# Moving the attention-probability transpose from TensorE to a scaled fp16 hi/lo DMA transpose, with deeper projection lookahead and repacked SBUF pools

A Trainium2 kernel in Tile, reviewed for correctness before it was run.

## The reference

~~~python
import numpy as np
import jax
import jax.numpy as jnp
def _softmax(x, axis=-1):
    return jax.nn.softmax(x, axis=axis)
def _gelu(x):
    return jax.nn.gelu(x, approximate=True)
def _silu(x):
    return jax.nn.silu(x)
def _sigmoid(x):
    return jax.nn.sigmoid(x)
def _layernorm(x, axis=-1, eps=1e-05):
    m = jnp.mean(x, axis=axis, keepdims=True)
    v = jnp.var(x, axis=axis, keepdims=True)
    return (x - m) / jnp.sqrt(v + eps)
def _scatter_add(tgt, idx, src, axis=0):
    return tgt.at[idx].add(src)
def _segment_sum(src, seg, n):
    return jax.ops.segment_sum(src, seg, n)
kernel_name = 'mk_decoder_preln_d1_seqx_r8_2d640b'
def setup_inputs(seed: int=0):
    np.random.seed(seed)
    _w = jnp.asarray
    def _rec_inputs():
        import jax
        import jax.numpy as jnp
        _rk = jax.random.key(seed)
        x = 0.0001212 + 1 * jax.random.normal(jax.random.fold_in(_rk, 1), (8, 128, 512), jnp.float32)
        _lenS = 128 - jax.random.randint(jax.random.fold_in(_rk, 7), (8,), 0, max(1, 128 // 4) + 1, jnp.int32)
        _lenS2 = 128 - jax.random.randint(jax.random.fold_in(_rk, 8), (8,), 0, max(1, 128 // 4) + 1, jnp.int32)
        _ctx_4096P = jax.random.normal(jax.random.fold_in(_rk, 11), (8, 16, 512), jnp.float32)
        _ctx_4096c = jax.random.dirichlet(jax.random.fold_in(_rk, 511), 0.3 * jnp.ones((16,), jnp.float32), (8, 128))
        _ctx_4096t = jnp.einsum('bsk,bkd->bsd', _ctx_4096c, _ctx_4096P)
        _ctx_4096t = _ctx_4096t * jax.lax.rsqrt(jnp.mean(jnp.square(_ctx_4096t)) + 1e-12) * 0.953939
        ctx_4096 = -0.000125008 + 0.999885 * (_ctx_4096t + 0.3 * jax.random.normal(jax.random.fold_in(_rk, 611), (8, 128, 512), jnp.float32))
        return (x, ctx_4096)
    x, ctx_4096 = _rec_inputs()
    def _L0_attn_setup():
        import jax, jax.numpy as jnp
        import numpy as np
        NUM_HEADS = 32
        NUM_KV_HEADS = 8
        HEAD_DIM = 128
        key = jax.random.key(seed)
        ks = jax.random.split(key, 5)
        B, S, H = (2, 256, 512)
        Dq = NUM_HEADS * HEAD_DIM
        Dkv = NUM_KV_HEADS * HEAD_DIM
        return {'hidden_states': jax.random.normal(ks[0], (B, S, H), jnp.float32), 'w_q': jax.random.normal(ks[1], (H, Dq), jnp.float32) * 0.02, 'w_k': jax.random.normal(ks[2], (H, Dkv), jnp.float32) * 0.02, 'w_v': jax.random.normal(ks[3], (H, Dkv), jnp.float32) * 0.02, 'w_o': jax.random.normal(ks[4], (Dq, H), jnp.float32) * 0.02}
    _L0_attn_all = _L0_attn_setup()
    _L0_attn_in = {k: v for k, v in _L0_attn_all.items() if k in ('w_q', 'w_k', 'w_v', 'w_o')}
    del _L0_attn_all
    def _L0_xattn_setup():
        import jax, jax.numpy as jnp
        import numpy as np
        N, C, S = (16, 64, 512)
        rng = jax.random.key(seed)
        k1, k2, k3 = jax.random.split(rng, 3)
        return {'key': jax.random.normal(k1, (N, C, S), dtype=jnp.float32), 'value': jax.random.normal(k2, (N, C, S), dtype=jnp.float32), 'query': jax.random.normal(k3, (N, C, S), dtype=jnp.float32)}
    _L0_xattn_all = _L0_xattn_setup()
    _L0_xattn_in = {k: v for k, v in _L0_xattn_all.items() if k in ()}
    del _L0_xattn_all
    def _L0_ffn_setup():
        import jax, jax.numpy as jnp
        import numpy as np
        HIDDEN = 512
        INTER = 1376
        GROUPSIZE = 128
        PACK = 8
        def dequant_gptq(qweight, scales, zeros, groupsize):
            K = qweight.shape[0] * PACK
            N = qweight.shape[1]
            k = jnp.arange(K)
            q = qweight[k // PACK, :] >> (k % PACK * 4)[:, None] & 15
            n = jnp.arange(N)
            z = zeros[:, n // PACK] >> (n % PACK * 4)[None, :] & 15
            s = scales.astype(jnp.float32)
            zp = (z.astype(jnp.float32) + 1.0) * s
            g = k // groupsize
            return q.astype(jnp.float32) * s[g] - zp[g]
        key = jax.random.key(seed)
        ks = jax.random.split(key, 11)
        imax = 2147483647
        G_h = HIDDEN // GROUPSIZE
        G_i = (INTER + GROUPSIZE - 1) // GROUPSIZE
        x = (jax.random.normal(ks[0], (2, 256, HIDDEN), dtype=jnp.float32) * 0.5).astype(jnp.float16)
        return {'x': x, 'gate_qweight': jax.random.randint(ks[1], (HIDDEN // PACK, INTER), 0, imax, dtype=jnp.int32), 'gate_scales': (jax.random.uniform(ks[2], (G_h, INTER), dtype=jnp.float32) * 0.01 + 0.001).astype(jnp.float16), 'gate_zeros': jax.random.randint(ks[3], (G_h, INTER // PACK), 0, imax, dtype=jnp.int32), 'up_qweight': jax.random.randint(ks[4], (HIDDEN // PACK, INTER), 0, imax, dtype=jnp.int32), 'up_scales': (jax.random.uniform(ks[5], (G_h, INTER), dtype=jnp.float32) * 0.01 + 0.001).astype(jnp.float16), 'up_zeros': jax.random.randint(ks[6], (G_h, INTER // PACK), 0, imax, dtype=jnp.int32), 'down_qweight': jax.random.randint(ks[7], (INTER // PACK, HIDDEN), 0, imax, dtype=jnp.int32), 'down_scales': (jax.random.uniform(ks[8], (G_i, HIDDEN), dtype=jnp.float32) * 0.01 + 0.001).astype(jnp.float16), 'down_zeros': jax.random.randint(ks[9], (G_i, HIDDEN // PACK), 0, imax, dtype=jnp.int32)}
    _L0_ffn_all = _L0_ffn_setup()
    _L0_ffn_in = {k: v for k, v in _L0_ffn_all.items() if k in ('gate_qweight', 'gate_scales', 'gate_zeros', 'up_qweight', 'up_scales', 'up_zeros', 'down_qweight', 'down_scales', 'down_zeros')}
    del _L0_ffn_all
    return {'x': x, 'ctx_4096': ctx_4096, 'L0_attn_w_q': _L0_attn_in['w_q'], 'L0_attn_w_k': _L0_attn_in['w_k'], 'L0_attn_w_v': _L0_attn_in['w_v'], 'L0_attn_w_o': _L0_attn_in['w_o'], 'L0_ffn_gate_qweight': _L0_ffn_in['gate_qweight'], 'L0_ffn_gate_scales': _L0_ffn_in['gate_scales'], 'L0_ffn_gate_zeros': _L0_ffn_in['gate_zeros'], 'L0_ffn_up_qweight': _L0_ffn_in['up_qweight'], 'L0_ffn_up_scales': _L0_ffn_in['up_scales'], 'L0_ffn_up_zeros': _L0_ffn_in['up_zeros'], 'L0_ffn_down_qweight': _L0_ffn_in['down_qweight'], 'L0_ffn_down_scales': _L0_ffn_in['down_scales'], 'L0_ffn_down_zeros': _L0_ffn_in['down_zeros']}
def reference(x, ctx_4096, L0_attn_w_q, L0_attn_w_k, L0_attn_w_v, L0_attn_w_o, L0_ffn_gate_qweight, L0_ffn_gate_scales, L0_ffn_gate_zeros, L0_ffn_up_qweight, L0_ffn_up_scales, L0_ffn_up_zeros, L0_ffn_down_qweight, L0_ffn_down_scales, L0_ffn_down_zeros):
    import jax
    import jax.numpy as jnp
    def _L0_attn_ref(hidden_states, w_q, w_k, w_v, w_o):
        import jax, jax.numpy as jnp
        import numpy as np
        NUM_HEADS = 32
        NUM_KV_HEADS = 8
        HEAD_DIM = 128
        B, S, _ = hidden_states.shape
        Hq, Hkv, D = (NUM_HEADS, NUM_KV_HEADS, HEAD_DIM)
        g = Hq // Hkv
        scale = D ** (-0.5)
        q = (hidden_states @ w_q).reshape(B, S, Hkv, g, D)
        k = (hidden_states @ w_k).reshape(B, S, Hkv, D)
        v = (hidden_states @ w_v).reshape(B, S, Hkv, D)
        scores = jnp.einsum('bqhgd,bkhd->bhgqk', q, k) * scale
        causal = jnp.tril(jnp.ones((S, S), dtype=bool))
        scores = jnp.where(causal, scores, -jnp.inf)
        probs = jax.nn.softmax(scores.astype(jnp.float32), axis=-1).astype(q.dtype)
        attn = jnp.einsum('bhgqk,bkhd->bqhgd', probs, v)
        attn = attn.reshape(B, S, Hq * D)
        return attn @ w_o
    def _L0_xattn_ref(key, value, query):
        import jax, jax.numpy as jnp
        import numpy as np
        N, C, S = (16, 64, 512)
        KC = key.shape[1]
        sim = jnp.einsum('ncs,nds->ncd', key, query) * KC ** (-0.5)
        sim = jax.nn.softmax(sim, axis=1)
        context = jnp.einsum('ncd,nds->ncs', sim, value)
        return context
    def _L0_ffn_ref(x, gate_qweight, gate_scales, gate_zeros, up_qweight, up_scales, up_zeros, down_qweight, down_scales, down_zeros):
        import jax, jax.numpy as jnp
        import numpy as np
        HIDDEN = 512
        INTER = 1376
        GROUPSIZE = 128
        PACK = 8
        def dequant_gptq(qweight, scales, zeros, groupsize):
            K = qweight.shape[0] * PACK
            N = qweight.shape[1]
            k = jnp.arange(K)
            q = qweight[k // PACK, :] >> (k % PACK * 4)[:, None] & 15
            n = jnp.arange(N)
            z = zeros[:, n // PACK] >> (n % PACK * 4)[None, :] & 15
            s = scales.astype(jnp.float32)
            zp = (z.astype(jnp.float32) + 1.0) * s
            g = k // groupsize
            return q.astype(jnp.float32) * s[g] - zp[g]
        B, S, H = x.shape
        x2 = x.reshape(-1, H).astype(jnp.float32)
        Wg = dequant_gptq(gate_qweight, gate_scales, gate_zeros, GROUPSIZE)
        Wu = dequant_gptq(up_qweight, up_scales, up_zeros, GROUPSIZE)
        Wd = dequant_gptq(down_qweight, down_scales, down_zeros, GROUPSIZE)
        gate = x2 @ Wg
        up = x2 @ Wu
        inter = gate * jax.nn.sigmoid(gate) * up
        out = (inter @ Wd).astype(jnp.float16)
        return out.reshape(B, S, H)
    x = x + _L0_attn_ref(_layernorm(x, axis=-1), L0_attn_w_q, L0_attn_w_k, L0_attn_w_v, L0_attn_w_o)
    x = x + _L0_xattn_ref(ctx_4096, ctx_4096, _layernorm(x, axis=-1))
    x = x + _L0_ffn_ref(_layernorm(x, axis=-1), L0_ffn_gate_qweight, L0_ffn_gate_scales, L0_ffn_gate_zeros, L0_ffn_up_qweight, L0_ffn_up_scales, L0_ffn_up_zeros, L0_ffn_down_qweight, L0_ffn_down_scales, L0_ffn_down_zeros)
    return x
_drawn_inputs = setup_inputs
def setup_inputs(seed=0):
    import zlib
    import numpy as np
    out = dict(_drawn_inputs(seed))
    spreads = {}
    factors = {}
    for name, (base, spread) in spreads.items():
        noise = np.random.default_rng([zlib.crc32(name.encode()), seed]).standard_normal(out[name].shape)
        drawn = base * np.exp(spread * noise) if base else spread * noise
        out[name] = jnp.asarray(drawn.astype(out[name].dtype))
    for name, factor in factors.items():
        out[name] = (out[name] * factor).astype(out[name].dtype)
    return out
~~~

## The kernel before

This version passed the check below.

~~~python
from contextlib import ExitStack
import concourse.bass as bass
import concourse.tile as tile
from concourse import mybir
from concourse.masks import make_identity
from concourse._compat import with_exitstack
F32 = mybir.dt.float32
F32R = mybir.dt.float32r
F16 = mybir.dt.float16
BF16 = mybir.dt.bfloat16
I32 = mybir.dt.int32
I8 = mybir.dt.int8
AF = mybir.ActivationFunctionType
ALU = mybir.AluOpType
PSUM = bass.MemoryType.PSUM
P = 128
B = 8
H = 512
KT = 4
NG = 8
GH = 4
NH = 32
HB = 4
TH = 512
INTER = 1376
NFT = 11
EPS = 1e-5
SCALE = 128 ** -0.5
BIG = 3.0e38
NEG = -1.0e37
TINY = 1.0e-20
NF_POOL = {"g": (0, 1, 2, 3, 4, 9, 10), "u": (0, 1, 2, 3, 4)}
@with_exitstack
def tile_decoder(
    ctx: ExitStack,
    tc: tile.TileContext,
    x: bass.AP,
    cx: bass.AP,
    wq: bass.AP,
    wk: bass.AP,
    wv: bass.AP,
    wo: bass.AP,
    gq: bass.AP,
    gs: bass.AP,
    gz: bass.AP,
    uq: bass.AP,
    us: bass.AP,
    uz: bass.AP,
    dq: bass.AP,
    dsc: bass.AP,
    dz: bass.AP,
    out: bass.AP,
):
    nc = tc.nc
    def pool(name, bufs=1, **kw):
        return tc.alloc_tile_pool(name=name, bufs=bufs, **kw)
    const = pool("const")
    xres = pool("xres")
    small = pool("small", 4)
    nqp = pool("nq")
    ident = const.tile([P, P], F32, name="ident")
    make_identity(nc, ident)
    mask = const.tile([P, P], F32, name="mask")
    nc.gpsimd.memset(mask, 0.0)
    nc.gpsimd.affine_select(
        mask, mask, [[-1, P]], ALU.is_ge, NEG, base=0, channel_multiplier=1
    )
    mhalf = const.tile([P, 1], F32, name="mhalf")
    nc.vector.memset(mhalf, -0.5)
    sh = const.tile([P, 1], I32, name="sh")
    nc.gpsimd.iota(sh, [[0, 1]], base=0, channel_multiplier=1)
    nc.vector.tensor_scalar(sh, sh, 7, 2, ALU.bitwise_and, ALU.logical_shift_left)
    xr = [xres.tile([P, H], F32, name=f"xr{b}", tag=f"xr{b}") for b in range(B)]
    def split(hi, lo, src, lo_eng=None):
        a = nc.scalar.copy(hi, src)
        b = (lo_eng or nc.vector).tensor_tensor(lo, src, hi.bitcast(F32), ALU.subtract)
        return a, b
    def issue_after(later, earlier):
        tc.add_manual_dep(
            later.ins,
            earlier.ins.name,
            mybir.DependencyInfo(mybir.DependencyClass.NoSync, mybir.DependencyReason.DATA),
            reason="pace",
        )
    def mm3(ps, parts, start=True, stop=True):
        n = len(parts)
        for i, (lh, ll, rh, rl) in enumerate(parts):
            nc.tensor.matmul(ps, lh, rh, start=start and i == 0, stop=False)
            nc.tensor.matmul(ps, lh, rl, start=False, stop=False)
            nc.tensor.matmul(ps, ll, rh, start=False, stop=stop and i == n - 1)
    def layernorm(dst, src):
        st = small.tile([P, 6], F32, name="st", tag="st")
        mv = small.tile([P, 2], F32, name="mv", tag="mv")
        first = nc.vector.bn_stats(st, src)
        nc.vector.bn_aggr(mv, st)
        rs = small.tile([P, 1], F32, name="rs", tag="rs")
        nc.vector.tensor_scalar(rs, mv[:, 1:2], EPS, None, ALU.add)
        rstd = small.tile([P, 1], F32, name="rstd", tag="rstd")
        power = nc.gpsimd.tensor_tensor(rstd, rs, mhalf, ALU.pow)
        last = nc.vector.tensor_scalar(
            dst, src, mv[:, 0:1], rstd, ALU.subtract, ALU.mult
        )
        return first, power, last
    psum = pool("psum", space=PSUM)
    BANKS = {"j": 2, "s": 2, "t": 1, "a": 1, "o": 2}
    def bank(tag, shape, name):
        return psum.tile(shape, F32, name=name, tag=tag, bufs=BANKS[tag])
    wop = pool("wo", 8)
    work = pool("work", 2)
    vp = pool("v", 8)
    kp = pool("k", 2)
    qp = pool("q", 6)
    rawp = pool("raw", 3)
    hp = pool("hT", side="right")
    wqp = pool("wq", 5, side="right")
    wkp = pool("wk", 1, side="right")
    wvp = pool("wv", 1, side="right")
    deqp = pool("deq", 1, side="right")
    hT = [
        [hp.tile([P, KT, TH], F32R, name=f"hT{p}{h}", tag=f"hT{p}{h}") for h in range(2)]
        for p in "hl"
    ]
    def prep(wpool, shape, src, name, fetched=None):
        raw = fetched or fetch(shape, src)
        hi = wpool.tile(shape, F32R, name=name + "h", tag=name + "h")
        lo = wpool.tile(shape, F32R, name=name + "l", tag=name + "l")
        return (hi, lo), split(hi, lo, raw, nc.gpsimd)
    def fetch(shape, src):
        raw = rawp.tile(shape, F32, name="raw", tag="raw")
        nc.sync.dma_start(raw, src)
        return raw
    wq_t, wk_t, wv_t, wo_t = {}, {}, {}, {}
    q_t, k_t, v_t = {}, {}, {}
    def cols(w, h):
        return w[:, h * P : (h + 1) * P].rearrange("(kt p) d -> p kt d", p=P)
    def prep_wq(h, fetched=None):
        wq_t[h], ins = prep(wqp, [P, KT, P], cols(wq, h), "wq", fetched)
        return ins
    def prep_wk(g, fetched=None):
        wk_t[g], ins = prep(wkp, [P, KT, P], cols(wk, g), "wk", fetched)
        return ins
    def prep_wv(pr, i):
        wv_t[pr, i], _ = prep(
            wvp,
            [P, 2, 2 * P],
            wv[i * 2 * P : (i + 1) * 2 * P, pr * 2 * P : (pr + 1) * 2 * P].rearrange(
                "(kt p) d -> p kt d", p=P
            ),
            f"wv{i}",
        )
    def prep_wo(h):
        wo_t[h], _ = prep(wop, [P, H], wo[h * P : (h + 1) * P, :], "wo")
    def transpose4(src, tag):
        ps = bank(tag, [P, KT, P], "ps_x")
        for k in range(KT):
            nc.tensor.transpose(ps[:, k, :], src[:, k * P : (k + 1) * P], ident)
        return ps
    def load_h(b, tag="s"):
        half, bb = divmod(b, HB)
        h1 = work.tile([P, H], F32, name="h1", tag=tag)
        ln = layernorm(h1, xr[b])
        ps = transpose4(h1, "o")
        cs = slice(bb * P, (bb + 1) * P)
        return ln + split(hT[0][half][:, :, cs], hT[1][half][:, :, cs], ps)
    def proj(ps, w, half, cs):
        wh, wl = w
        mm3(
            ps,
            [
                (wh[:, k, :], wl[:, k, :], hT[0][half][:, k, cs], hT[1][half][:, k, cs])
                for k in range(KT)
            ],
        )
    def proj_q(g, half, j, pieces=(slice(0, TH),)):
        ps = bank("j", [P, TH], "ps_q")
        qh = qp.tile([P, TH], F32R, name="qh", tag="qh")
        ql = qp.tile([P, TH], F32R, name="ql", tag="ql")
        q_t[g, half, j] = qh, ql
        for cs in pieces:
            proj(ps[:, cs], wq_t[g * GH + j], half, cs)
            split(qh[:, cs], ql[:, cs], ps[:, cs])
            yield
    def proj_k(g, half, pieces=((0, HB),)):
        ps = bank("j", [P, HB, P], "ps_k")
        k2 = kp.tile([P, HB, 2, P], F32R, name="k2", tag="k2")
        k_t[g, half] = k2
        for b0, b1 in pieces:
            cs = slice(b0 * P, b1 * P)
            proj(ps[:, b0:b1, :].rearrange("p b t -> p (b t)"), wk_t[g], half, cs)
            split(k2[:, b0:b1, 0, :], k2[:, b0:b1, 1, :], ps[:, b0:b1, :])
            yield
    def proj_v(pr, b):
        half, bb = divmod(b, HB)
        cs = slice(bb * P, (bb + 1) * P)
        ps = bank("j", [P, 2 * P], "ps_v")
        parts = []
        for k in range(KT):
            wh, wl = wv_t[pr, k // 2]
            parts.append(
                (
                    hT[0][half][:, k, cs],
                    hT[1][half][:, k, cs],
                    wh[:, k % 2, :],
                    wl[:, k % 2, :],
                )
            )
        mm3(ps, parts)
        vh = vp.tile([P, 2 * P], F32R, name="vh", tag="vh")
        vl = vp.tile([P, 2 * P], F32R, name="vl", tag="vl")
        split(vh, vl, ps)
        v_t[pr, b] = vh, vl
    def softmax_rows(s, psums, nheads, masked, mul_eng):
        negm = small.tile([P, nheads], F32, name="negm", tag="negm")
        sums = small.tile([P, nheads], F32, name="sums", tag="sums")
        rec = small.tile([P, nheads], F32, name="rec", tag="rec")
        j = 0
        for ps in psums:
            n = ps.shape[1]
            if masked:
                nc.vector.tensor_tensor(
                    s[:, j : j + n, :],
                    ps[:, :, P : 2 * P],
                    mask.unsqueeze(1).to_broadcast([P, n, P]),
                    ALU.add,
                )
            else:
                nc.scalar.copy(s[:, j : j + n, :], ps[:, :, P : 2 * P])
            for i in range(n):
                nc.vector.tensor_tensor_reduce(
                    s[:, j + i, :],
                    ps[:, i, 0:P],
                    s[:, j + i, :],
                    -SCALE,
                    BIG,
                    ALU.add,
                    ALU.min,
                    negm[:, j + i : j + i + 1],
                )
            j += n
        for i in range(nheads):
            nc.scalar.activation(
                s[:, i, :],
                s[:, i, :],
                AF.Exp,
                bias=negm[:, i : i + 1],
                scale=-1.0,
                accum_out=sums[:, i : i + 1],
            )
        nc.vector.reciprocal(rec, sums)
        mul_eng.tensor_tensor(
            s, s, rec.unsqueeze(2).to_broadcast([P, nheads, P]), ALU.mult
        )
    def run(gen):
        for _ in gen:
            pass
    st_p = {}
    st_t = {}
    st_a = {}
    def att_s(g, b):
        half, bb = divmod(b, HB)
        k2 = k_t[g, half]
        cs = slice(bb * P, (bb + 1) * P)
        pss = []
        for jp in range(2):
            ps = bank("s", [P, 2, 2 * P], "ps_sc")
            for i in range(2):
                qh, ql = q_t[g, half, 2 * jp + i]
                rhs = k2[:, bb, :, :].rearrange("p a t -> p (a t)")
                nc.tensor.matmul(ps[:, i, :], qh[:, cs], rhs, start=True, stop=False)
                nc.tensor.matmul(ps[:, i, :], ql[:, cs], rhs, start=False, stop=True)
            pss.append(ps)
        s = work.tile([P, GH, P], F32, name="s", tag="s")
        softmax_rows(s, pss, GH, True, nc.gpsimd)
        st_p[g, b] = s
    def att_t(g, b):
        pr = st_p.pop((g, b))
        ps = bank("t", [P, GH, P], "ps_pt")
        for j in range(GH):
            nc.tensor.transpose(ps[:, j, :], pr[:, j, :], ident)
        th = work.tile([P, GH * P], F32R, name="th", tag="th")
        tl = work.tile([P, GH * P], F32R, name="tl", tag="tl")
        split(th, tl, ps.rearrange("p a t -> p (a t)"))
        st_t[g, b] = th, tl
    def att_v(g, b):
        th, tl = st_t.pop((g, b))
        vh, vl = v_t[g // 2, b]
        cs = slice((g % 2) * P, (g % 2 + 1) * P)
        ps = bank("a", [P, GH * P], "ps_at")
        mm3(ps, [(vh[:, cs], vl[:, cs], th, tl)])
        ah = work.tile([P, GH * P], F32R, name="ah", tag="ah")
        al = work.tile([P, GH * P], F32R, name="al", tag="al")
        split(ah, al, ps)
        st_a[g, b] = ah, al
    def att_o(g, b):
        ah, al = st_a.pop((g, b))
        ps = bank("o", [P, H], "ps_o")
        parts = []
        for j in range(GH):
            wh, wl = wo_t[g * GH + j]
            js = slice(j * P, (j + 1) * P)
            parts.append((ah[:, js], al[:, js], wh, wl))
        mm3(ps, parts)
        return nc.vector.tensor_tensor(xr[b], ps, xr[b], ALU.add)
    n8 = {
        "g": nqp.tile([P, KT, INTER], I8, name="n8g"),
        "u": nqp.tile([P, KT, INTER], I8, name="n8u"),
        "d": nqp.tile([P, NFT, H], I8, name="n8d"),
    }
    quant = {
        "g": (gq, gz, gs, KT, INTER),
        "u": (uq, uz, us, KT, INTER),
        "d": (dq, dz, dsc, NFT, H),
    }
    sT = {}
    rT = {}
    def col_scales(m, after):
        _, _, src, ngr, n = quant[m]
        nt = (n + P - 1) // P
        sT[m] = nqp.tile([P, nt, ngr], F32, name="sT" + m)
        nc.gpsimd.memset(sT[m], 1.0)
        ps = bank("j", [P, nt, ngr], "ps_st")
        for c0 in range(0, n, H):
            cw = min(n - c0, H)
            s16 = deqp.tile([P, 2 * H], F16, name="s16", tag="qr", bufs=2)
            nc.sync.dma_start(s16[:ngr, :cw], src[:, c0 : c0 + cw])
            s32 = deqp.tile([P, H], F32, name="s32", tag="qr", bufs=2)
            issue_after(nc.vector.tensor_copy(s32[:ngr, :cw], s16[:ngr, :cw]), after)
            for k in range(0, cw, P):
                w = min(P, cw - k)
                nc.tensor.transpose(
                    ps[:w, (c0 + k) // P, :], s32[:ngr, k : k + w], ident[:ngr, :ngr]
                )
        full = n // P
        nc.scalar.copy(sT[m][:, :full, :], ps[:, :full, :])
        if full < nt:
            w = n - full * P
            nc.scalar.copy(sT[m][:w, full, :], ps[:w, full, :])
        rT[m] = nqp.tile([P, nt, ngr], F32, name="rT" + m)
        nc.vector.tensor_scalar(rT[m], sT[m], 0.0, TINY, ALU.is_equal, ALU.mult)
        nc.vector.tensor_tensor(sT[m], sT[m], rT[m], ALU.add)
        nc.vector.reciprocal(rT[m], sT[m])
        nc.vector.tensor_tensor(
            rT[m][:, :, : ngr - 1], sT[m][:, :, : ngr - 1], rT[m][:, :, 1:], ALU.mult
        )
    def dequant(m, g, c0, c1, after):
        qsrc, zsrc, _, _, _ = quant[m]
        n = c1 - c0
        rows = min(16, qsrc.shape[0] - g * 16)
        p = rows * 8
        qr = deqp.tile([P, H], I32, name="qr", tag="qr", bufs=2)
        nc.sync.dma_start(
            qr[:p, :n],
            qsrc[g * 16 : g * 16 + rows, c0:c1]
            .rearrange("r n -> r () n")
            .to_broadcast([rows, 8, n]),
        )
        zw = deqp.tile([P, H // 8], I32, name="zw", tag="zw", bufs=2)
        nc.sync.dma_start(
            zw[:p, : n // 8],
            zsrc[g : g + 1, c0 // 8 : c1 // 8].to_broadcast([p, n // 8]),
        )
        zi = deqp.tile([P, H // 8, 8], I32, name="zi", tag="zi", bufs=1)
        for e in range(8):
            ins = nc.vector.tensor_scalar(
                zi[:p, : n // 8, e],
                zw[:p, : n // 8],
                4 * e,
                15,
                ALU.logical_shift_right,
                ALU.bitwise_and,
            )
            issue_after(ins, after)
        qi = deqp.tile([P, H], I32, name="qi", tag="qi", bufs=1)
        nc.vector.tensor_scalar(
            qi[:p, :n], qr[:p, :n], sh[:p], 15, ALU.logical_shift_right, ALU.bitwise_and
        )
        nc.vector.scalar_tensor_tensor(
            n8[m][:p, g, c0:c1],
            qi[:p, :n],
            -1.0,
            zi[:p, : n // 8, :].rearrange("p a e -> p (a e)"),
            ALU.add,
            ALU.subtract,
        )
    chunks = []
    for m in "gud":
        _, _, _, ngr, n = quant[m]
        for g in range(ngr):
            for c0 in range(0, n, H):
                chunks.append((m, g, c0, min(n, c0 + H)))
    def load_x(b):
        nc.sync.dma_start(xr[b], x[b])
    load_x(0)
    load_x(1)
    raw_k = fetch([P, KT, P], cols(wk, 0))
    load_x(2)
    load_x(3)
    raw_q = fetch([P, KT, P], cols(wq, 0))
    kgen = proj_k(0, 0, ((0, 2), (2, 4)))
    qgen = proj_q(0, 0, 0, (slice(0, 2 * P), slice(2 * P, 4 * P)))
    ln0 = load_h(0, "s")
    ln1 = load_h(1, "th")
    prep_wk(0, raw_k)
    next(kgen)
    ln2 = load_h(2, "ah")
    ln3 = load_h(3, "tl")
    issue_after(ln2[0], ln1[2])
    issue_after(ln2[2], ln1[4])
    issue_after(ln3[2], ln1[4])
    hi, lo = prep_wq(0, raw_q)
    issue_after(hi, ln1[3])
    issue_after(lo, ln3[1])
    next(qgen)
    next(kgen)
    next(qgen)
    warm = const.tile([P, TH], BF16, name="warm")
    nc.vector.memset(warm, 0.0)
    ps = bank("a", [P, TH], "ps_w")
    for _ in range(12):
        nc.tensor.matmul(ps, warm[:, :P], warm, start=True, stop=True)
    for j in range(1, GH):
        prep_wq(j)
    prep_wv(0, 0)
    prep_wv(0, 1)
    for j in range(1, GH):
        run(proj_q(0, 0, j))
    for b in range(HB, B):
        load_x(b)
    for b in range(HB):
        proj_v(0, b)
    for b in range(HB, B):
        ln = load_h(b)
        issue_after(ln[0], ln3[4])
    for j in range(GH):
        prep_wo(j)
    fl = {}
    xt = {"x": "j", "s": "j", "o": "j"}
    def x0(b):
        c = xa.tile([P, H], F32, name="c", tag="c")
        nc.sync.dma_start(c, cx[b])
        ch = xa.tile([P, H], F32R, name="ch", tag="ch")
        cl = xa.tile([P, H], F32R, name="cl", tag="cl")
        split(ch, cl, c, nc.gpsimd)
        psc = transpose4(c, xt["x"])
        c2 = xa.tile([P, KT, 2, P], F32R, name="c2", tag="c2", bufs=1)
        split(c2[:, :, 0, :], c2[:, :, 1, :], psc)
        fl["c", b] = ch, cl, c2
    def xA(b):
        h2 = xa.tile([P, H], F32, name="h2", tag="h", bufs=1)
        layernorm(h2, xr[b])
        psq = transpose4(h2, xt["x"])
        qh = xa.tile([P, KT, P], F32R, name="xqh", tag="xqh")
        ql = xa.tile([P, KT, P], F32R, name="xql", tag="xql", bufs=1)
        split(qh, ql, psq)
        fl["q", b] = qh, ql
    def xB(b):
        ch, cl, c2 = fl["c", b]
        qh, ql = fl.pop(("q", b))
        pss = bank(xt["s"], [P, 1, 2 * P], "ps_xs")
        for k in range(KT):
            rhs = c2[:, k, :, :].rearrange("p a t -> p (a t)")
            nc.tensor.matmul(pss[:, 0, :], qh[:, k, :], rhs, start=k == 0, stop=False)
            nc.tensor.matmul(pss[:, 0, :], ql[:, k, :], rhs, start=False, stop=k == KT - 1)
        s = xa.tile([P, 1, P], F32, name="xs", tag="xs")
        softmax_rows(s, [pss], 1, False, nc.vector)
        ph = xa.tile([P, P], F32R, name="xph", tag="xph")
        pl_ = xa.tile([P, P], F32R, name="xpl", tag="xpl")
        split(ph, pl_, s[:, 0, :])
        fl["p", b] = ph, pl_
    def xC(b):
        ch, cl, c2 = fl.pop(("c", b))
        ph, pl_ = fl.pop(("p", b))
        pso = bank(xt["o"], [P, H], "ps_xo")
        mm3(pso, [(ph, pl_, ch, cl)])
        nc.vector.tensor_tensor(xr[b], pso, xr[b], ALU.add)
    units = [(g, h) for g in range(NG - 2) for h in range(2)]
    units += [(NG - 2, 0), (NG - 1, 0), (NG - 2, 1), (NG - 1, 1)]
    steps = [(g, h * HB + bb) for g, h in units for bb in range(HB)]
    XATT = len(steps) - 2 * HB
    def projects_v(u):
        return u < len(units) and units[u][0] % 2 == 0
    free = [
        i for i in range(8, XATT) if not (projects_v(i // HB + 1) and i % HB in (1, 2))
    ]
    chunk_steps = free[: len(chunks)]
    assert len(chunk_steps) == len(chunks)
    x_steps = {
        1: lambda: (x0(0), xA(0)),
        2: lambda: (xB(0), x0(1), xA(1)),
        3: lambda: (xC(0), xB(1), x0(2), xA(2)),
        4: lambda: (xC(1), xB(2), x0(3), xA(3)),
        5: lambda: (xC(2), xB(3), h3_load(0), h3_load(1)),
        6: lambda: (xC(3), h3_load(2), x0(4)),
        7: lambda: (h3_load(3), xA(4)),
    }
    nf = {}
    def nf_load(m, t):
        w = min(P, INTER - t * P)
        if t < 5:
            nf[m, t] = wqp.tile(
                [P, KT, P], F32R, name="nf", tag={"g": "wqh", "u": "wql"}[m]
            )
        else:
            nf[m, t] = wop.tile(
                [P, KT, P], F32R, name="nf", tag={"g": "woh", "u": "wol"}[m]
            )
        eng = nc.gpsimd.tensor_copy if t in NF_POOL[m] else nc.scalar.copy
        eng(nf[m, t][:, :, :w], n8[m][:, :, t * P : t * P + w])
    h3 = {}
    def h3_load(b, tag="j"):
        half, bb = divmod(b, HB)
        if bb == 0:
            h3[half] = [
                hp.tile([P, KT, TH], F32R, name=f"h3{p}", tag=f"hT{p}{half}") for p in "hl"
            ]
        t = xa.tile([P, H], F32, name="h3", tag="h", bufs=1)
        layernorm(t, xr[b])
        ps = transpose4(t, tag)
        cs = slice(bb * P, (bb + 1) * P)
        split(h3[half][0][:, :, cs], h3[half][1][:, :, cs], ps)
    att_s(0, 0)
    prev = None
    for i, (g, b) in enumerate(steps):
        u, bb = divmod(i, HB)
        half = b // HB
        if i == XATT + 1:
            for pl in (deqp, wvp, wkp):
                pl.release()
            xa = pool("xa", 2, side="right", reuse_waits="tile")
        att_t(g, b)
        def proj_piece():
            if u + 1 == len(units):
                return
            ng, nhalf = units[u + 1]
            if bb == 0:
                run(proj_k(ng, nhalf))
            run(proj_q(ng, nhalf, bb))
            if projects_v(u + 1) and bb in (1, 2):
                for q in range(2):
                    proj_v(ng // 2, nhalf * HB + (bb - 1) * 2 + q)
        last = bb == HB - 1
        if i + 1 < len(steps) and not last:
            att_s(*steps[i + 1])
        if prev is not None:
            paced = att_o(*prev)
        att_v(g, b)
        proj_piece()
        if i + 1 < len(steps) and last:
            att_s(*steps[i + 1])
        if u + 2 < len(units) and units[u + 2][0] != units[u + 1][0]:
            prep_wq(units[u + 2][0] * GH + bb)
            if bb == 1:
                prep_wk(units[u + 2][0])
        if u + 1 < len(units) and units[u + 1][0] != g:
            prep_wo(units[u + 1][0] * GH + bb)
        if g % 2 == 0 and half == 1 and bb >= 2 and g // 2 + 1 < NG // 2:
            prep_wv(g // 2 + 1, bb - 2)
        if 3 <= i < 6:
            col_scales("gud"[i - 3], paced)
        if i in chunk_steps:
            dequant(*chunks[chunk_steps.index(i)], paced)
        if i - XATT in x_steps:
            x_steps[i - XATT]()
        for t in range(9):
            if i == XATT + (t + 1 if t < 5 else t - 1):
                nf_load("g", t)
                nf_load("u", t)
        prev = (g, b)
    att_o(*prev)
    for pl in (rawp, qp, kp, vp, work):
        pl.release()
    fw = pool("fw", reuse_waits="tile")
    fp = pool("fp", 2, reuse_waits="tile")
    ring = ["j", "s", "o"]
    count = [0, 0]
    class Chain:
        def __init__(self, rounds, w, ratios, parts, finish, act=None):
            self.rounds, self.w, self.ratios = rounds, w, ratios
            self.parts, self.finish, self.act = parts, finish, act
        def emit(self, r):
            if r == 0:
                count[0] += 1
                self.ps = bank(ring[count[0] % 3], [P, TH], "ps_c")
            ps = self.ps[: self.w]
            lh, rh, rl = self.parts(r)
            nc.tensor.matmul(ps, lh, rh, start=r == 0, stop=False, skip_group_check=r > 0)
            nc.tensor.matmul(ps, lh, rl, start=False, stop=True, skip_group_check=r > 0)
            if r == self.rounds - 1:
                self.finish(ps)
                return
            sc = self.ratios[: self.w, r : r + 1]
            count[1] += 1
            act = count[1] % 2 if self.act is None or r < 8 else self.act
            if act:
                nc.scalar.activation(ps, ps, AF.Copy, scale=sc)
            else:
                nc.vector.tensor_scalar(ps, ps, sc, None, ALU.mult)
    sg_t = {}
    it_t = {}
    def gate_up(half, t, m):
        w = min(P, INTER - t * P)
        def parts(g):
            hh, hl = h3[half]
            return nf[m, t][:, g, :w], hh[:, g, :], hl[:, g, :]
        def finish(ps):
            sc = sT[m][:w, t, KT - 1 : KT]
            if m == "g":
                sg = fp.tile([P, TH], F32, name="sg", tag="sg")
                nc.scalar.activation(sg[:w], ps, AF.Silu, scale=sc)
                sg_t[half, t] = sg
                return
            sg = sg_t.pop((half, t))
            pr = fp.tile([P, TH], F32, name="pr", tag="pr")
            nc.vector.scalar_tensor_tensor(pr[:w], ps, sc, sg[:w], ALU.mult, ALU.mult)
            ih = fw.tile([P, TH], F32R, name="ih", tag="ih", bufs=NFT)
            il = fw.tile([P, TH], F32R, name="il", tag="il", bufs=NFT)
            split(ih[:w], il[:w], pr[:w], nc.gpsimd if t % 2 or half == 0 else nc.vector)
            it_t[half, t] = ih, il
        return Chain(KT, w, rT[m][:, t, :], parts, finish)
    nd_t = {}
    def down_w(g):
        w = min(P, INTER - g * P)
        nd_t[g] = fw.tile([P, H], F32R, name="nfd", tag="nfd", bufs=NFT)
        for c in range(0, H, H // 2):
            cs = slice(c, c + H // 2)
            nc.gpsimd.tensor_copy(nd_t[g][:w, cs], n8["d"][:w, g, cs])
    def down(half, ct):
        cs = slice(ct * P, (ct + 1) * P)
        def parts(g):
            w = min(P, INTER - g * P)
            ih, il = it_t[half, g]
            return nd_t[g][:w, cs], ih[:w], il[:w]
        def finish(ps):
            o = late[0].tile([P, TH], F32, name="oT", tag="oT", bufs=4)
            sc = sT["d"][:, ct, NFT - 1 : NFT]
            if ct % 2:
                nc.scalar.activation(o, ps, AF.Copy, scale=sc)
            else:
                nc.vector.tensor_scalar(o, ps, sc, None, ALU.mult)
            pt = bank("ta"[ct % 2], [P, HB, P], "ps_f")
            for bb in range(HB):
                nc.tensor.transpose(pt[:, bb, :], o[:, bb * P : (bb + 1) * P], ident)
            o16 = late[0].tile([P, HB, P], F16, name="o16", tag="o16", bufs=2)
            nc.scalar.copy(o16, pt)
            ob = late[0].tile([P, HB, P], F32, name="ob", tag="ob", bufs=2)
            for bb in range(HB):
                b = half * HB + bb
                nc.vector.tensor_tensor(
                    ob[:, bb, :], xr[b][:, cs], o16[:, bb, :], ALU.add
                )
            nc.sync.dma_start(
                out[half * HB : (half + 1) * HB, :, cs].rearrange("b p c -> p b c"), ob
            )
        return Chain(NFT, P, rT["d"][:, ct, :], parts, finish, ct % 2 if half else None)
    xt.update(x="t", s="a", o="a")
    late = []
    def free_xa():
        xa.release()
        late.append(pool("late", side="right", reuse_waits="tile"))
    NC = 2 * NFT
    events = []
    D0, G1 = NC, NC + NFT
    D1 = G1 + NC
    for half, (gs_, ds_) in enumerate([(0, D0), (G1, D1)]):
        for c in range(NC):
            ch = gate_up(half, c // 2, "gu"[c % 2])
            for r in range(KT):
                events.append((gs_ + c + r, 1, c, lambda ch=ch, r=r: ch.emit(r)))
        for ct in range(KT):
            ch = down(half, ct)
            for r in range(NFT):
                st = ct * (0.5 if half else 1)
                events.append((ds_ + st + r, 1, NC + ct, lambda ch=ch, r=r: ch.emit(r)))
    xs = [
        lambda: (xB(4), x0(5), xA(5)),
        lambda: (xC(4), xB(5)),
        lambda: (x0(6), xA(6), h3_load(4, "t")),
        lambda: (xC(5), xB(6)),
        lambda: (x0(7), xA(7), h3_load(5, "t")),
        lambda: (xC(6), xB(7)),
        lambda: (xC(7), h3_load(6, "t")),
        lambda: h3_load(7, "t"),
        free_xa,
    ]
    for k, f in enumerate(xs):
        events.append((3 * k, 0, 1, f))
    for g in range(NFT):
        events.append((8 + g, 2, 0, lambda g=g: down_w(g)))
    for t in range(9, NFT):
        for k, m in enumerate("gu"):
            events.append((6 + 2 * (t - 9) + k, 2, 0, lambda m=m, t=t: nf_load(m, t)))
    for e in sorted(events, key=lambda e: e[:3]):
        e[3]()
    for pl in (late[0], wqp, hp, fp, fw, wop, psum, nqp, small, xres, const):
        pl.release()
_INS = [
    "x",
    "ctx_4096",
    "L0_attn_w_q",
    "L0_attn_w_k",
    "L0_attn_w_v",
    "L0_attn_w_o",
    "L0_ffn_gate_qweight",
    "L0_ffn_gate_scales",
    "L0_ffn_gate_zeros",
    "L0_ffn_up_qweight",
    "L0_ffn_up_scales",
    "L0_ffn_up_zeros",
    "L0_ffn_down_qweight",
    "L0_ffn_down_scales",
    "L0_ffn_down_zeros",
]
_OUTS = [((8, 128, 512), "float32")]
def kernel(**inputs):
    import numpy as _np
    import concourse.bacc as _bacc
    import concourse.tile as _tile
    from concourse import mybir as _mybir
    from concourse.bass_utils import run_bass_kernel_spmd as _run
    nc = _bacc.Bacc(
        "TRN2", target_bir_lowering=False, num_devices=1, dynamic_dma_scratch_size=1024
    )
    arrays, args = {}, []
    for name in _INS:
        a = _np.ascontiguousarray(inputs[name])
        arrays[f"in_{name}_dram"] = a
        args.append(
            nc.dram_tensor(
                f"in_{name}_dram", a.shape, _mybir.dt.from_np(a.dtype), kind="ExternalInput"
            ).ap()
        )
    for i, (shape, dtype) in enumerate(_OUTS):
        dt = _mybir.dt.from_np(_np.dtype(dtype))
        args.append(nc.dram_tensor(f"out_{i}_dram", shape, dt, kind="ExternalOutput").ap())
    with _tile.TileContext(nc, schedule_with_timeline_sim=True) as tc:
        tile_decoder(tc, *args)
    r = _run(nc, [arrays], core_ids=[0])
    got = tuple(r.results[0][f"out_{i}_dram"] for i in range(len(_OUTS)))
    return got[0]
~~~

## The change

The attention loop stops transposing probabilities on TensorE. `att_s` scales them by 2^15, splits them into an fp16 high and low half, and sends both through one `dma_start_transpose`. `att_t` then only rescales the two halves into the F32R operands of the value matmul. Projections are issued one step further ahead so the DMA latency is hidden, and several buffers are reduced or shared to pay for the new tiles and the seventh query slot.

~~~diff
--- before.py
+++ after.py
@@ -28,8 +28,9 @@
 SCALE = 128 ** -0.5
 BIG = 3.0e38
 NEG = -1.0e37
 TINY = 1.0e-20
+PSCALE = 2.0**15
 NF_POOL = {"g": (0, 1, 2, 3, 4, 9, 10), "u": (0, 1, 2, 3, 4)}
 @with_exitstack
 def tile_decoder(
     ctx: ExitStack,
@@ -108,9 +109,9 @@
     wop = pool("wo", 8)
     work = pool("work", 2)
     vp = pool("v", 8)
     kp = pool("k", 2)
-    qp = pool("q", 6)
+    qp = pool("q", 7)
     rawp = pool("raw", 3)
     hp = pool("hT", side="right")
     wqp = pool("wq", 5, side="right")
     wkp = pool("wk", 1, side="right")
@@ -270,26 +271,33 @@
                 nc.tensor.matmul(ps[:, i, :], ql[:, cs], rhs, start=False, stop=True)
             pss.append(ps)
         s = work.tile([P, GH, P], F32, name="s", tag="s")
         softmax_rows(s, pss, GH, True, nc.gpsimd)
-        st_p[g, b] = s
+        rows = s.rearrange("p a t -> p (a t)")
+        pb = work.tile([P, 2, GH * P], F16, name="pb", tag="pb", bufs=1)
+        nc.scalar.activation(pb[:, 0, :], rows, AF.Copy, scale=PSCALE)
+        nc.gpsimd.scalar_tensor_tensor(
+            pb[:, 1, :], rows, PSCALE, pb[:, 0, :], ALU.mult, ALU.subtract
+        )
+        pt = work.tile([P, 2 * GH, P], F16, name="pt", tag="pt")
+        nc.sync.dma_start_transpose(pt, pb.rearrange("p a t -> p (a t)"))
+        st_p[g, b] = pt
     def att_t(g, b):
-        pr = st_p.pop((g, b))
-        ps = bank("t", [P, GH, P], "ps_pt")
-        for j in range(GH):
-            nc.tensor.transpose(ps[:, j, :], pr[:, j, :], ident)
-        th = work.tile([P, GH * P], F32R, name="th", tag="th")
-        tl = work.tile([P, GH * P], F32R, name="tl", tag="tl")
-        split(th, tl, ps.rearrange("p a t -> p (a t)"))
+        pt = st_p.pop((g, b))
+        th = work.tile([P, GH * P], F32R, name="th", tag="th", bufs=1)
+        tl = work.tile([P, GH * P], F32R, name="tl", tag="tl", bufs=1)
+        for k, t in enumerate((th, tl)):
+            half = pt[:, k * GH : (k + 1) * GH, :].rearrange("p a t -> p (a t)")
+            nc.vector.tensor_scalar(t, half, 1.0 / PSCALE, None, ALU.mult)
         st_t[g, b] = th, tl
     def att_v(g, b):
         th, tl = st_t.pop((g, b))
         vh, vl = v_t[g // 2, b]
         cs = slice((g % 2) * P, (g % 2 + 1) * P)
         ps = bank("a", [P, GH * P], "ps_at")
         mm3(ps, [(vh[:, cs], vl[:, cs], th, tl)])
-        ah = work.tile([P, GH * P], F32R, name="ah", tag="ah")
-        al = work.tile([P, GH * P], F32R, name="al", tag="al")
+        ah = work.tile([P, GH * P], F32R, name="ah", tag="ah", bufs=1)
+        al = work.tile([P, GH * P], F32R, name="al", tag="al", bufs=1)
         split(ah, al, ps)
         st_a[g, b] = ah, al
     def att_o(g, b):
         ah, al = st_a.pop((g, b))
@@ -412,9 +420,9 @@
     issue_after(lo, ln3[1])
     next(qgen)
     next(kgen)
     next(qgen)
-    warm = const.tile([P, TH], BF16, name="warm")
+    warm = work.tile([P, TH], BF16, name="warm", tag="pb", bufs=1)
     nc.vector.memset(warm, 0.0)
     ps = bank("a", [P, TH], "ps_w")
     for _ in range(12):
         nc.tensor.matmul(ps, warm[:, :P], warm, start=True, stop=True)
@@ -517,37 +525,35 @@
         layernorm(t, xr[b])
         ps = transpose4(t, tag)
         cs = slice(bb * P, (bb + 1) * P)
         split(h3[half][0][:, :, cs], h3[half][1][:, :, cs], ps)
+    def proj_piece(u, j):
+        if u >= len(units):
+            return
+        g, half = units[u]
+        if j == 0:
+            run(proj_k(g, half))
+        run(proj_q(g, half, j))
+        if projects_v(u) and j in (1, 2):
+            for q in range(2):
+                proj_v(g // 2, half * HB + (j - 1) * 2 + q)
     att_s(0, 0)
+    proj_piece(1, 0)
     prev = None
     for i, (g, b) in enumerate(steps):
         u, bb = divmod(i, HB)
         half = b // HB
         if i == XATT + 1:
             for pl in (deqp, wvp, wkp):
                 pl.release()
             xa = pool("xa", 2, side="right", reuse_waits="tile")
-        att_t(g, b)
-        def proj_piece():
-            if u + 1 == len(units):
-                return
-            ng, nhalf = units[u + 1]
-            if bb == 0:
-                run(proj_k(ng, nhalf))
-            run(proj_q(ng, nhalf, bb))
-            if projects_v(u + 1) and bb in (1, 2):
-                for q in range(2):
-                    proj_v(ng // 2, nhalf * HB + (bb - 1) * 2 + q)
-        last = bb == HB - 1
-        if i + 1 < len(steps) and not last:
+        if i + 1 < len(steps):
             att_s(*steps[i + 1])
+        proj_piece(*divmod(i + 1 + HB, HB))
         if prev is not None:
             paced = att_o(*prev)
+        att_t(g, b)
         att_v(g, b)
-        proj_piece()
-        if i + 1 < len(steps) and last:
-            att_s(*steps[i + 1])
         if u + 2 < len(units) and units[u + 2][0] != units[u + 1][0]:
             prep_wq(units[u + 2][0] * GH + bb)
             if bb == 1:
                 prep_wk(units[u + 2][0])
~~~

## The check

The check is the build for the chip, then a run in the instruction-level simulator with its race detector on. The run must end, and the outputs must be finite and agree with the reference within bounds. The ways it can end:

A. it passes
B. a data race: two accesses to the same memory (SBUF, PSUM or DRAM) that nothing orders, a PSUM bank conflict among them
C. a semaphore race: a wait that different increments can meet, or an increment or clear that is not ordered with a wait and can change what the wait sees
D. deadlock or hang: instructions wait on each other for ever, whether the build finds the cycle, the simulator stops, or the run times out
E. NaN or inf turns up in an output or on the way
F. wrong values: finite, but they differ from the reference by more than the check allows
G. a read of memory that was never written or still holds another tile's data, or an access out of bounds
H. the build refuses the kernel: no space, an operand or instruction that the hardware rules do not allow, or a check of the builder such as low-precision accumulation
I. the chip stops the program with an error

## The review, before the run

**Ordering.** Every new buffer is a Tile tile, so Tile's tracking covers ACT and Pool writing `pb`, SP reading it, and DVE reading `pt`. All crossbar transposes are issued from `nc.sync`. That is one descriptor stream, so the two-stream corruption in the Trainium skill's "DMA: Bandwidth & Descriptors" page cannot arise.

**Slots, in code order.**
- `pb` (1): `att_s(i+1)` waits for the transpose of step i, issued earlier. `warm` uses the slot before that and is finished after its 12 matmuls.
- `pt` (2): `att_s(i+1)` needs `pt(i-1)`, consumed by `att_t` in the previous trip.
- `th`, `tl` (1): freed by `att_v(i-1)`.
- `ah`, `al` (1): freed by `att_o(*prev)`, which precedes `att_v(g, b)` in the same trip.
- `q` (7): piece (u,j) runs at i=4u+j-5. For j=3 it needs the slot of unit u-1, j=0, last read by `att_s(4u-1)` earlier in that trip. Seven is exactly enough.
- `k2` (2): `proj_k` of unit u at i=4u-5 needs unit u-2, last read at i=4u-6.
- `v` (8): unit 4 writes at i=12,13, and the old tiles for b=0..3 are last read at i=8..11. Unit 14 writes at i=52,53, after i=47.

No slot waits on later code.

**Weights against the earlier projections.**
- `wq` for unit 2 is prepared at i=0..3 and used at i=3..6.
- `wk` for g=1 is prepared at i=1 and used at i=3.
- Re-prepared heads 24..27 are loaded at i=48..51 and used at i=51..54. Heads 28..31 are loaded at i=52..55 and used at i=55..58.
- `wk` for g=7 is loaded at i=53 and used at i=55.
- `wv` and `wk` are finished before the release at i=57.
- `nf_load` starts at i=57 with a free `wqh` slot.

**PSUM.** The loop no longer touches bank `t`. The other tags keep their counts, and projections still precede their readers.

**Layout.** `pt[:, k*GH:(k+1)*GH, :]` expects out[p,a,q] = in[q, a*128+p]. That gives the same [key, head, query] order as the old per-head transposes. It depends on the three-dimensional blocked output form of `dma_start_transpose`, which nothing else in the file uses. The dtype is 2-byte and the partition count is 128.

**Numerics.** A probability of at most about 1 becomes about 32768, below fp16's 65504. Masked entries are 0. The low half is formed from the stored high half, so the pair keeps about 22 bits. The absolute floor is near 2^-40 after rescaling. Scaling by 2^-15 is exact.

**SBUF.** Per partition, with 32-byte padding, the tightest moment is after `xa` opens.
- The left side is 146752 bytes.
- `hp` plus `wqp` is 53248 bytes.
- `xa` is 27648 bytes.

The total is 227648. If the 1024-byte DMA scratch is all that is reserved, 228352 of 224 KiB remain, leaving 704 bytes spare. With `warm` still in `const` it would overrun by 320 bytes, which explains that move.

**Least trusted place.** `load_h(1, "th")`, `load_h(2, "ah")` and `load_h(3, "tl")` allocate from `work` with the default two buffers. The attention tiles now ask for `bufs=1` on the same tags. If the builder requires equal counts, it refuses. If it takes the larger or first count, `work` grows by 6144 bytes and `xa` no longer fits. The fine packing suggests the count of one is what takes effect, but no line proves it.

The second doubt is `nc.gpsimd.scalar_tensor_tensor` with mixed fp32 and fp16 operands, new on that engine here. Its operands are all in SBUF, so the PSUM ban does not apply.

The dataflow closes everywhere else, so the remaining risk is mostly at build time.

A 0.56, B 0.02, C 0.01, D 0.05, E 0.02, F 0.07, G 0.02, H 0.24, I 0.01

Forecast: A

## The result

The version was refused by the build.

~~~text
ValueError: I-566: Engine Pool is invalid for TensorScalarPtr instruction. Must be DVE. A scalar_tensor_tensor runs only on the Vector engine (DVE), and the compiler refuses the program. Use nc.vector.scalar_tensor_tensor
  line 742, in kernel: tile_decoder(tc, *args)
  line 539, in tile_decoder: att_s(0, 0)
  line 278, in att_s: nc.gpsimd.scalar_tensor_tensor(
~~~

## The repair

A later version passed the same check. Against the failing version:

~~~diff
--- before.py
+++ after.py
@@ -158,7 +158,7 @@
         return ps
     def load_h(b, tag="s"):
         half, bb = divmod(b, HB)
-        h1 = work.tile([P, H], F32, name="h1", tag=tag)
+        h1 = work.tile([P, H], F32, name="h1", tag=tag, bufs=2 if tag in ("s", "pt") else 1)
         ln = layernorm(h1, xr[b])
         ps = transpose4(h1, "o")
         cs = slice(bb * P, (bb + 1) * P)
@@ -210,7 +210,7 @@
         vl = vp.tile([P, 2 * P], F32R, name="vl", tag="vl")
         split(vh, vl, ps)
         v_t[pr, b] = vh, vl
-    def softmax_rows(s, psums, nheads, masked, mul_eng):
+    def softmax_rows(s, psums, nheads, masked, mul_eng, scale=None):
         negm = small.tile([P, nheads], F32, name="negm", tag="negm")
         sums = small.tile([P, nheads], F32, name="sums", tag="sums")
         rec = small.tile([P, nheads], F32, name="rec", tag="rec")
@@ -248,6 +248,8 @@
                 accum_out=sums[:, i : i + 1],
             )
         nc.vector.reciprocal(rec, sums)
+        if scale is not None:
+            mul_eng.tensor_scalar(rec, rec, scale, None, ALU.mult)
         mul_eng.tensor_tensor(
             s, s, rec.unsqueeze(2).to_broadcast([P, nheads, P]), ALU.mult
         )
@@ -271,13 +273,11 @@
                 nc.tensor.matmul(ps[:, i, :], ql[:, cs], rhs, start=False, stop=True)
             pss.append(ps)
         s = work.tile([P, GH, P], F32, name="s", tag="s")
-        softmax_rows(s, pss, GH, True, nc.gpsimd)
+        softmax_rows(s, pss, GH, True, nc.gpsimd, PSCALE)
         rows = s.rearrange("p a t -> p (a t)")
         pb = work.tile([P, 2, GH * P], F16, name="pb", tag="pb", bufs=1)
-        nc.scalar.activation(pb[:, 0, :], rows, AF.Copy, scale=PSCALE)
-        nc.gpsimd.scalar_tensor_tensor(
-            pb[:, 1, :], rows, PSCALE, pb[:, 0, :], ALU.mult, ALU.subtract
-        )
+        nc.scalar.copy(pb[:, 0, :], rows)
+        nc.gpsimd.tensor_tensor(pb[:, 1, :], rows, pb[:, 0, :], ALU.subtract)
         pt = work.tile([P, 2 * GH, P], F16, name="pt", tag="pt")
         nc.sync.dma_start_transpose(pt, pb.rearrange("p a t -> p (a t)"))
         st_p[g, b] = pt
~~~

## Which parts matter

Each of these was run through the same check:

- only the part of the repair at lines 161 to 161 (from `h1 = work.tile([P, H], F32, name="h1", tag=tag)`) of the failing version: was refused by the build, as before
- only the part of the repair at lines 213 to 213 (from `def softmax_rows(s, psums, nheads, masked, mul_eng):`) of the failing version: was refused by the build, as before
- the repair without its part at lines 161 to 161 (from `h1 = work.tile([P, H], F32, name="h1", tag=tag)`) of the failing version: was refused by the build ("AssertionError: In a pool, same tags must have the same bufs, align_bytes and offset, but bufs 1 != 2 or align_bytes 32 != 32 or offset None != None for th /   line 742, in kernel: tile_decoder(tc, *args) /   line 554, in tile_decoder: att_t(g, b)")
- the repair without its part at lines 251 to 251 (from `mul_eng.tensor_tensor(`) of the failing version: gave wrong values ("output 0 (8, 128, 512): relative error 1.377e-01 (under 2e-2 is asked for); farthest at (3, 0, 482): -3.392791271209717 for -7.859764099121094")
- the repair without its part at lines 274 to 280 (from `softmax_rows(s, pss, GH, True, nc.gpsimd)`) of the failing version: was refused by the build, as before

## Why

**The fault.** `att_s` forms the low half of the probabilities with a fused instruction on the Pool engine:

`nc.gpsimd.scalar_tensor_tensor(pb[:, 1, :], rows, PSCALE, pb[:, 0, :], ALU.mult, ALU.subtract)`

The tool answers that a `scalar_tensor_tensor` "runs only on the Vector engine (DVE)". The refusal concerns the pairing of operation and engine. Shapes, dtypes, values and waits play no part in the message.

The trace shows when it happens. `att_s(0, 0)` at line 539, ahead of the main loop, is the first call of `att_s`. The build stops inside it, so nothing was simulated.

**A second fault behind the first.** The change gives `th`, `tl` and `ah` in `att_t` and `att_v` a `bufs=1`. `load_h(1, "th")`, `load_h(2, "ah")` and `load_h(3, "tl")` had already allocated `h1` under the same tags from `work`, whose default is two. The failing build never reached this, because `att_t` is first called later, inside the loop. The repair without its line 161 part does reach it, and stops with "same tags must have the same bufs", naming `th` with 1 against 2.

**What the repair does.**
- Lines 274–280 remove the refused instruction. The high half becomes `nc.scalar.copy(pb[:, 0, :], rows)` and the low half `nc.gpsimd.tensor_tensor(..., ALU.subtract)`, which Pool accepts. Without this part the build is refused as before.
- A plain subtract cannot apply the 2^15 factor, so `rows` must arrive already scaled. The part at line 251 does that by multiplying `rec` by `scale` before the normalising product. The part at line 213 adds the parameter, and `None` leaves the cross-attention call in `xB` unchanged.
- Without line 251 the kernel builds, but `att_t` still multiplies by `1.0 / PSCALE`. Attention probabilities are then about 2^-15 of their value and the attention branch nearly vanishes. The run shows a relative error of 1.377e-01.
- The part at line 161 makes `h1` ask for one buffer under `th`, `ah` and `tl`, and two under `s`. It cures the second fault only. Alone it leaves the first refusal in place.

These are cures. The Pool engine gets an operation it accepts, and each tag has one buffer count. A power-of-two factor is exact apart from range limits, so moving it into `rec` keeps the intended hi/lo split.

**What has nothing to do with it.** The repair leaves the DMA transpose, the layout of `pt`, `qp` at seven, the earlier projections and the move of `warm` as they were, and the later version passes. The `"pt"` entry in `tag in ("s", "pt")` matches no `load_h` call printed here.

**Not settled.** Dropping the line 213 part alone was not run; the six-argument call would then not match the function. Keeping the fused form on `nc.vector`, as the message suggests, together with the line 161 part was not run. The SBUF byte totals are not printed by any tool; the passing version shows only that its layout fits.

## On a chip

The build refuses the program, so no instruction of it reaches a chip. The tool message names an engine rule for the first fault; what the silicon would do with such an instruction on Pool is not shown. The unequal buffer counts are an assertion of the pool allocator, and nothing shown ties them to hardware.

## The review in hindsight

The review forecast A and gave H 0.24, although it had picked out both lines that the build refuses.

At the first refusal the review fell short with a sentence that is true in itself: "Its operands are all in SBUF, so the PSUM ban does not apply." That closes a question about memory and leaves open whether Pool can run the operation at all. The review noted the call was "new on that engine here" but followed it up with the memory question alone. Both existing uses, in `dequant` and in `gate_up`, are `nc.vector.scalar_tensor_tensor`, while Pool's arithmetic and copies in the file are `tensor_tensor` and `tensor_copy`. The mixed fp32 and fp16 operands, named as part of the doubt, were not what the message refused: the repair keeps them on Pool, in a `tensor_tensor`, and passes.

At the second refusal the step that went wrong is "The fine packing suggests the count of one is what takes effect". This reads the buffer rule from the apparent purpose of the layout. Elsewhere the file keeps one count per tag: `bank` always passes `BANKS[tag]`, every `qr` tile says `bufs=2`, and `h2` and `h3` both say `bufs=1` for `h`. The change edited one side of `th`, `tl` and `ah` only. Choosing that as the least trusted place was right, and a later run confirmed it as a refusal.

Its account of the transpose layout and of the slot order is consistent with the passing version, which keeps both.

## What to carry to other kernels

When a change moves work to another engine, check for each instruction that the engine runs that operation, apart from whether it can reach the operands' memory; `scalar_tensor_tensor` is refused on Pool, while `tensor_tensor` and `tensor_scalar` passed there. When a tile's `bufs` changes, search for every other allocation with the same tag in that pool, including tags passed as arguments, because unequal counts are refused. When a scale factor moves to another step, check that it is applied exactly once before the step that undoes it.
